# Causal multi-head attention with normalized queries and keys, null keys, residual

A Trainium2 kernel in Tile, and a series of changes to it. Each change is traced through the code, then its result is given.

The kernel normalizes 128-row token tiles, projects keys, values and queries with split high and low fp16 operands, and runs causal attention with a row maximum before the final projection. Work is traced by Python generators: four `Stream` objects issue matmuls in order of `due()`, and `Flow` objects, whose waits are counted down on every 800 ns `tick`, normalize, load and evacuate PSUM. Each projection group accumulates in one of two `pj` slots, and its evacuation passes through a `kqv` tile, for keys and queries after `qn` and `sq` tiles, before a store to DRAM scratch. While `early[0]` is true, the pool `wst` (`wp`) holds weight staging and half of the working tiles; it closes when the guard stream starts, and `pk` and `pp` open in its place. From then on `_Queue` chains the ScalarE and GpSimd instructions in program order, while the framework supplies all other ordering from tile accesses and slots.

## The inputs

The reference program's inputs, by name, type and shape:

~~~text
L0_attn_x: float32 [8, 1024, 512]
L0_attn_norm_g: float32 [512]
L0_attn_norm_b: float32 [512]
L0_attn_Wq: float32 [512, 1024]
L0_attn_Wkv: float32 [512, 2048]
L0_attn_q_scale: float32 [64]
L0_attn_k_scale: float32 [64]
L0_attn_null_kv: float32 [16, 4, 64]
L0_attn_Wout: float32 [1024, 512]
L0_ffn_attn_mask: bool [2048, 2048]
L0_ffn_Wg: float32 [512, 16]
L0_ffn_Wq: float32 [16, 512, 64]
L0_ffn_bq: float32 [16, 64]
L0_ffn_Wkv: float32 [16, 512, 128]
L0_ffn_bkv: float32 [16, 128]
L0_ffn_Wo: float32 [16, 64, 512]
L0_ffn_bo: float32 [512]
L0_ffn_ln_g: float32 [512]
L0_ffn_ln_b: float32 [512]
~~~

## The kernel

This version passes the check below.

~~~python
import collections
import contextlib
import math
import numpy as np
import concourse.bass as bass
import concourse.tile as tile
from concourse import mybir
from concourse._compat import with_exitstack
F32 = mybir.dt.float32
F16 = mybir.dt.float16
BF16 = mybir.dt.bfloat16
AF = mybir.ActivationFunctionType
ALU = mybir.AluOpType
AX = mybir.AxisListType
PSUM = bass.MemoryType.PSUM
DRAM = bass.MemoryType.DRAM
EPS = 1e-5
H = 16
DH = 64
N = 1024
D = 512
NQB = N // 128
NPAIR = H // 2
SX = 256.0
SZ = 8.0
SW = 256.0
SK = 16.0
SV = 16.0
LOGSP = 9.0 * math.log(2.0)
BIG = -1.0e30
NBUF = 4
PB = 4
PFB = 3
OFB = 2
KQB = 4
QNB = 3
SKEW = 3
GLEAD = 2
PLEAD = 3
FLAG = 2
GAP = 2
FBURST = 0.2
SLOT = 0.8
POOL_LO = {(1, 2)}
AUG0 = 111
U = (0, 50, 0, 0, 0, 0)
SSA = (0, 0)
EB = 3
NULLW = 60
G0 = 0
AH = 2
VP = (0, 0)
NL = (0, 0)
EA = (1, 1, 1, 1)
EGAP = 2
EPIN = 0
ELAG = 2
PIN = ["scalar", "gpsimd"]
def _slopes():
    start = 2.0 ** (-2.0 ** (-(math.log2(H) - 3)))
    return np.array([start * start**i for i in range(H)], dtype=np.float32)
def shape_constants():
    tok = np.arange(N)
    kaug = np.zeros((64, N), np.float32)
    kaugn = np.zeros((64, 2), np.float32)
    qaug = np.zeros((H, 17, N), np.float32)
    s = _slopes() * np.float32(256.0)
    hi = s.astype(np.float16).astype(np.float32)
    lo = s - hi
    for r in range(NQB):
        for half in range(2):
            row = 47 + 2 * r + half
            kaug[row] = (tok - 128 * r) / 16.0
            kaugn[row] = (np.array([-2, -1]) - 128 * r) / 16.0
            qaug[:, row - 47] = np.where(tok[None, :] // 128 == r, (lo if half else hi)[:, None], 0.0)
    kaug[63] = SK
    kaugn[63] = SK
    kaugn = np.tile(kaugn[:, None, :], (1, H, 1)).reshape(64, 2 * H)
    pick = np.zeros((128, NQB), np.float32)
    for row in range(128):
        if (row % 64) < 48:
            pick[row, (row % 16) // 2] = 1.0
    return {
        "kaug": kaug.astype(np.float16),
        "kaugn": kaugn.astype(np.float16),
        "qaug": qaug.astype(np.float16),
        "pick": pick.astype(np.float16),
    }
class _Queue:
    def __init__(self, tc, eng):
        self.tc, self.eng, self.last, self.on = tc, eng, None, True
    def __getattr__(self, name):
        f = getattr(self.eng, name)
        if not callable(f):
            return f
        def call(*a, **k):
            r = f(*a, **k)
            ins = getattr(r, "ins", None)
            if ins is not None:
                if self.last is not None and self.on:
                    self.tc.add_manual_dep(
                        ins, self.last,
                        mybir.DependencyInfo(mybir.DependencyClass.NoSync, mybir.DependencyReason.DATA),
                        reason="program order")
                self.last = ins.name
            return r
        return call
class InOrder:
    def __init__(self, tc, names):
        self._nc = tc.nc
        for n in names:
            setattr(self, n, _Queue(tc, getattr(tc.nc, n)))
    def __getattr__(self, name):
        return getattr(self._nc, name)
@with_exitstack
def attention_block(ctx, tc, x, norm_g, norm_b, Wq, Wkv, q_scale, k_scale, null_kv, Wout, ln_g, ln_b,
                    kaug, kaugn, qaug, pick, out):
    nc = InOrder(tc, PIN)
    for q in PIN:
        getattr(nc, q).on = bool(EPIN)
    B = x.shape[0]
    const = ctx.enter_context(tc.tile_pool(name="const", bufs=1))
    pa = ctx.enter_context(tc.tile_pool(name="pa", bufs=2))
    pn = ctx.enter_context(tc.tile_pool(name="pn", bufs=2))
    sm = ctx.enter_context(tc.tile_pool(name="sm", bufs=4))
    dr = ctx.enter_context(tc.tile_pool(name="dr", bufs=1, space=DRAM))
    ps_p = ctx.enter_context(tc.tile_pool(name="ps_p", bufs=2, space=PSUM))
    ps_g = ctx.enter_context(tc.tile_pool(name="ps_g", bufs=2, space=PSUM))
    ps_s = ctx.enter_context(tc.tile_pool(name="ps_s", bufs=2, space=PSUM))
    ps_o = ctx.enter_context(tc.tile_pool(name="ps_o", bufs=2, space=PSUM))
    flows = []
    gap = [EGAP]
    early = [True]
    sent = collections.Counter()
    class Flow:
        def __init__(self, gen):
            self.gen, self.wait, self.done = gen, 1, False
            flows.append(self)
        def step(self):
            w = next(self.gen, None)
            if w is None:
                self.done = True
                flows.remove(self)
            else:
                self.wait = w
        def finish(self):
            while not self.done:
                self.step()
    def tick():
        for f in list(flows):
            f.wait -= 1
            if f.wait <= 0 and not f.done:
                f.step()
    def urgent(i):
        return tc.high_priority(U[i]) if U[i] and (early[0] or i < 4) else contextlib.nullcontext()
    def cost(n):
        return max(27.0, n / 2.4) + 3.0
    def fl(ap):
        return ap.rearrange("p a b -> p (a b)")
    nc.scalar.preload_act_table_set("natural_log_exp_and_others")
    def rows(ap, width, name):
        t = const.tile([128, width], F32, name=name)
        nc.sync.dma_start(t, ap.unsqueeze(0).to_broadcast([128, width]))
        return t
    ident = const.tile([128, 128], BF16, name="ident")
    nc.gpsimd.memset(ident, 0.0)
    nc.gpsimd.affine_select(out=ident, in_=ident, pattern=[[-1, 128]], compare_op=ALU.not_equal,
                            fill=1.0, base=0, channel_multiplier=1)
    upper = const.tile([128, 128], BF16, name="upper")
    nc.gpsimd.memset(upper, BIG)
    nc.gpsimd.affine_select(out=upper, in_=upper, pattern=[[1, 128]], compare_op=ALU.is_gt,
                            fill=0.0, base=0, channel_multiplier=-1)
    gmask = const.tile([128, N], BF16, name="gmask")
    nc.gpsimd.memset(gmask[:, : N - 128], 0.0)
    nc.gpsimd.tensor_copy(gmask[:, N - 128 :], upper)
    def rsqrt(v, width, gain, tag, box):
        y = sm.tile([128, width], F32, name=tag + "y", tag=tag + "y")
        nc.scalar.activation(y, v, AF.Ln)
        nc.scalar.activation(y, y, AF.Exp, scale=-0.5)
        yield gap[0]
        t = sm.tile([128, width], F32, name=tag + "t", tag=tag + "t")
        nc.gpsimd.tensor_tensor(t, y, y, ALU.mult)
        nc.gpsimd.tensor_tensor(t, t, v, ALU.mult)
        nc.gpsimd.tensor_scalar(t, t, -0.5 * gain, 1.5 * gain, ALU.mult, ALU.add)
        nc.gpsimd.tensor_tensor(y, y, t, ALU.mult)
        box.append(y)
        yield gap[0]
    def weight(rows_, cols, name):
        return tuple(const.tile([128, rows_ // 128, cols], F16, name=name + x) for x in "hl")
    def split_weight(w, pool, src, cols, o, chunks, ahead):
        for c in chunks:
            st = pool.tile([128, 512], F32, name="wst", tag="wst", bufs=7)
            nc.sync.dma_start(st, src[c * 128 : (c + 1) * 128, cols])
            ahead.append((w, c, o, st))
    def split_chunk(w, c, o, st, eng):
        hi, lo = w[0][:, c, o : o + 512], w[1][:, c, o : o + 512]
        nc.scalar.activation(hi, st, AF.Copy, scale=SW)
        eng.scalar_tensor_tensor(lo, st, SW, hi, ALU.mult, ALU.subtract)
    wk, wv, wq = weight(D, 1024, "wk"), weight(D, 1024, "wv"), weight(D, 1024, "wq")
    wo = weight(1024, D, "wo")
    def nulls():
        nkv = null_kv.rearrange("h (n s) d -> s (h n) d", s=2)
        nk = wp.tile([32, DH], F32, name="nk", tag="nk", bufs=2)
        nc.sync.dma_start(nk, nkv[0])
        nsq = wp.tile([32, DH], F32, name="nsq", tag="nsq", bufs=1)
        yield 4
        nc.vector.tensor_mul(nsq, nk, nk)
        nss = sm.tile([128, 1], F32, name="nss", tag="nss")
        nc.vector.memset(nss, 1.0)
        nc.vector.tensor_reduce(nss[:32], nsq, AX.X, ALU.add)
        nc.vector.tensor_scalar_max(nss, nss, 1e-24)
        box = []
        yield from rsqrt(nss, 1, SK, "n", box)
        nrn = box[0]
        nc.vector.tensor_scalar(nk, nk, nrn[:32, 0:1], None, ALU.mult)
        nkf = wp.tile([32, 2, DH], F16, name="nkf", tag="nkf", bufs=1)
        nc.vector.tensor_copy(nkf[:, 0], nk)
        nc.vector.tensor_tensor(nkf[:, 1], nk, nkf[:, 0], ALU.subtract)
        yield 1
        nc.sync.dma_start_transpose(kan.unsqueeze(1), fl(nkf))
        yield 4
        nc.sync.dma_start(kbn[0:64], kan[0:64])
        nc.sync.dma_start(kbn[64:128], kaugn)
        nv = wp.tile([32, DH], F32, name="nv", tag="nk", bufs=2)
        nc.sync.dma_start(nv, nkv[1])
        nvf = wp.tile([32, 2, 65], F16, name="nvf", tag="nvf", bufs=1)
        yield 4
        nc.scalar.activation(nvf[:, 0, 0:64], nv, AF.Copy, scale=SV)
        nc.vector.scalar_tensor_tensor(nvf[:, 1, 0:64], nv, SV, nvf[:, 0, 0:64], ALU.mult, ALU.subtract)
        nc.vector.memset(nvf[:, 0, 64:65], 1.0)
        nc.vector.memset(nvf[:, 1, 64:65], 0.0)
        yield 2
        nvd = dr.tile([32, 2, 65], F16, name="nvd")
        nc.sync.dma_start(nvd, nvf)
        yield 4
        nvs = nvd.rearrange("(p e n) s d -> e s n p d", e=2, n=2)
        nvz = dr.tile([2, 4, NQB, 2, NPAIR, 65], F16, name="nvz")
        zero = wp.tile([16, NPAIR * 65], F16, name="zero", tag="zero", bufs=1)
        nc.vector.memset(zero, 0.0)
        for e in range(2):
            for part, s in ((0, 0), (1, 0), (2, 1)):
                for i in range(2):
                    nc.sync.dma_start(nvz[e, part, :, i], nvs[e, s, i].unsqueeze(0).to_broadcast([NQB, NPAIR, 65]))
            nc.sync.dma_start(nvz[e, 3].rearrange("q n p d -> (q n) (p d)"), zero)
        yield 6
        nvr = wp.tile([128, NPAIR, 65], F16, name="nvr", tag="nvr", bufs=1)
        nc.sync.dma_start(nvr, nvz.rearrange("e s q n p d -> (e s q n) p d"))
        pickt = const.tile([128, NQB], F16, name="pickt")
        nc.sync.dma_start(pickt, pick)
        yield 6
        for pr in range(NPAIR):
            nc.gpsimd.tensor_tensor(vsel[:, pr], nvr[:, pr].unsqueeze(1).to_broadcast([128, NQB, 65]),
                                    pickt.unsqueeze(2).to_broadcast([128, NQB, 65]), ALU.mult)
            yield 2
    kan = const.tile([128, 2 * H], F16, name="kan")
    kbn = const.tile([128, 2 * H], F16, name="kbn")
    vsel = const.tile([128, NPAIR, NQB, 65], F16, name="vsel")
    qscr = [dr.tile([N, H * 128], F16, name=f"qscr{b}") for b in range(B)]
    kscr = [dr.tile([N, H * 128], F16, name=f"kscr{b}") for b in range(B)]
    vscr = [dr.tile([N, H * 129], F16, name=f"vscr{b}") for b in range(B)]
    oscr = [dr.tile([N, NPAIR * 256], F16, name=f"oscr{b}") for b in range(B)]
    base = [dr.tile([N, D], F32, name=f"base{b}") for b in range(B)]
    nts = {}
    def norm_stats(v, tag):
        st = sm.tile([128, nc.vector.BN_STATS_DIM], F32, name=tag + "st", tag=tag + "st")
        nc.vector.bn_stats(st, v)
        mv = sm.tile([128, nc.vector.BN_AGGR_DIM], F32, name=tag + "mv", tag=tag + "mv")
        nc.vector.bn_aggr(mv, st)
        ve = sm.tile([128, 1], F32, name=tag + "ve", tag=tag + "ve")
        nc.vector.tensor_scalar_add(ve, mv[:, 1:2], EPS)
        return mv, ve
    def normalize(T, pl, lag):
        b, tt = divmod(T, NQB)
        rs = slice(tt * 128, (tt + 1) * 128)
        xt = pl.tile([128, D], F32, name="xt", tag="xt")
        nc.sync.dma_start(xt, x[b, rs])
        yield 4
        mv1, ve = norm_stats(xt, "l1")
        yield 1
        r1 = []
        yield from rsqrt(ve, 1, 1.0, "l1", r1)
        xn = pl.tile([128, D], F32, name="xn", tag="xn", bufs=1)
        nc.vector.tensor_scalar(xn, xt, mv1[:, 0:1], r1[0][:, 0:1], ALU.subtract, ALU.mult)
        mv2, ve = norm_stats(xn, "l2")
        yield 1
        nat = pl.tile([128, 4, D], F16, name="nat", tag="nat", bufs=1)
        nc.scalar.activation(nat[:, 0], xn, AF.Copy, scale=SX)
        r2 = []
        yield from rsqrt(ve, 1, 1.0, "l2", r2)
        z = pl.tile([128, D], F32, name="z", tag="z")
        nc.vector.tensor_scalar(z, xn, mv2[:, 0:1], r2[0][:, 0:1], ALU.subtract, ALU.mult)
        (nc.gpsimd if NL[not early[0]] else nc.vector).scalar_tensor_tensor(
            nat[:, 1], xn, SX, nat[:, 0], ALU.mult, ALU.subtract)
        yield lag
        zg = pl.tile([128, D], F32, name="zg", tag="zg", bufs=1)
        eng = nc.vector if early[0] and EA[0] else nc.gpsimd
        eng.tensor_tensor(zg, z, gz, ALU.mult)
        yield lag
        eng.tensor_tensor(zg, zg, bz, ALU.add)
        yield lag
        nc.scalar.copy(nat[:, 2], zg)
        yield 1
        (nc.gpsimd if NL[not early[0]] else nc.vector).tensor_tensor(nat[:, 3], zg, nat[:, 2], ALU.subtract)
        yield 1 + 2 * NL[not early[0]]
        nt = pl.tile([128, 16, 128], F16, name="nt", tag="nt")
        nc.sync.dma_start_transpose(nt, fl(nat))
        nts[T] = nt
        yield 1
        nc.gpsimd.tensor_tensor(z, z, gl, ALU.mult)
        yield lag
        nc.gpsimd.tensor_tensor(z, z, bl, ALU.add)
        yield lag
        nc.gpsimd.tensor_tensor(z, z, xt, ALU.add)
        yield 2
        nc.sync.dma_start(base[b][rs], z)
    turn = [0]
    def room(tag, bufs, shape, dt):
        turn[0] += 1
        pool = wp if early[0] and turn[0] // 2 % 2 else pn
        return pool.tile(shape, dt, name=tag, tag=tag, bufs=EB if pool is wp else bufs)
    def normed(p, floor, gain, tag, box):
        qn = room("qn", QNB, [128, 8, DH], F32)
        with urgent(0):
            nc.scalar.copy(fl(qn), p)
        sq = pn.tile([128, 8, DH], F32, name="sq", tag="sq", bufs=1)
        ss = sm.tile([128, 8], F32, name=tag + "ss", tag=tag + "ss")
        if SSA[not early[0]]:
            for i in range(8):
                nc.scalar.activation(sq[:, i], qn[:, i], AF.Square, accum_out=ss[:, i : i + 1])
                if i % 4 == 3:
                    yield 1
        else:
            nc.scalar.activation(sq, qn, AF.Square)
            yield gap[0]
            nc.vector.tensor_reduce(ss, sq, AX.X, ALU.add)
        nc.vector.tensor_scalar_max(ss, ss, floor)
        yield gap[0]
        rn = []
        yield from rsqrt(ss, 8, gain, tag, rn)
        nc.vector.tensor_tensor(qn, qn, rn[0].unsqueeze(2).to_broadcast([128, 8, DH]), ALU.mult)
        box.append(qn)
        yield gap[0]
    def evac_k(p, b, rs, half):
        box = []
        yield from normed(p, (1e-12 * SX * SW) ** 2, SK, "k", box)
        ko = room("kqv", KQB, [128, 8, 129], F16)[:, :, 0:128]
        nc.scalar.copy(ko[:, :, 0:64], box[0])
        yield gap[0]
        eng = nc.vector if early[0] and EA[1] else nc.gpsimd
        eng.tensor_tensor(ko[:, :, 64:128], box[0], ko[:, :, 0:64], ALU.subtract)
        yield gap[0] + 1
        sent["kq", b] += 1
        nc.sync.dma_start(kscr[b][rs, half * 1024 : half * 1024 + 1024].rearrange("p (h d) -> p h d", d=128), ko)
    def evac_q(p, b, rs, half):
        box = []
        yield from normed(p, (1e-12 * SZ * SW) ** 2, 1.0, "q", box)
        qn = box[0]
        eng = nc.vector if early[0] and EA[2] else nc.gpsimd
        eng.tensor_tensor(qn, qn, qks.unsqueeze(1).to_broadcast([128, 8, DH]), ALU.mult)
        yield gap[0] + 1
        qo = room("kqv", KQB, [128, 8, 129], F16)[:, :, 0:128]
        nc.scalar.copy(qo[:, :, 64:128], qn)
        yield gap[0]
        eng = nc.vector if early[0] and EA[3] else nc.gpsimd
        eng.tensor_tensor(qo[:, :, 0:64], qn, qo[:, :, 64:128], ALU.subtract)
        yield gap[0] + 1
        sent["kq", b] += 1
        nc.sync.dma_start(qscr[b][rs, half * 1024 : half * 1024 + 1024].rearrange("p (h d) -> p h d", d=128), qo)
    def evac_v(p, b, rs, half):
        vo = room("kqv", KQB, [128, 8, 129], F16)
        pv = p.rearrange("p (h d) -> p h d", d=DH)
        if VP[not early[0]]:
            vf = room("qn", QNB, [128, 8, DH], F32)
            nc.scalar.activation(vf, pv, AF.Copy, scale=SV / (SX * SW))
            nc.gpsimd.memset(vo[:, :, 128:129], 1.0)
            nc.scalar.copy(vo[:, :, 64:128], vf)
            yield gap[0]
            nc.gpsimd.tensor_tensor(vo[:, :, 0:64], vf, vo[:, :, 64:128], ALU.subtract)
            yield 1
        else:
            with urgent(4):
                nc.scalar.activation(vo[:, :, 64:128], pv, AF.Copy, scale=SV / (SX * SW))
            nc.gpsimd.memset(vo[:, :, 128:129], 1.0)
            yield gap[0] - 1 if early[0] else gap[0]
            with urgent(5):
                nc.vector.scalar_tensor_tensor(vo[:, :, 0:64], pv, SV / (SX * SW), vo[:, :, 64:128], ALU.mult,
                                               ALU.subtract)
        yield gap[0]
        sent["v", b] += 1
        nc.sync.dma_start(vscr[b][rs, half * 8 * 129 : (half + 1) * 8 * 129], fl(vo))
    def project(T):
        b, tt = divmod(T, NQB)
        rs = slice(tt * 128, (tt + 1) * 128)
        nt = nts.pop(T)
        for half in range(2):
            cols = slice(half * 512, half * 512 + 512)
            for w, first, evac in ((wk, 0, evac_k), (wv, 0, evac_v), (wq, 8, evac_q)):
                weights_ready(w, half)
                p = ps_p.tile([128, 512], F32, name="pj", tag="pj")
                for c in range(4):
                    hi, lo = nt[:, first + c], nt[:, first + 4 + c]
                    nc.tensor.matmul(p, hi, w[0][:, c, cols], start=(c == 0), stop=False)
                    yield cost(512)
                    nc.tensor.matmul(p, hi, w[1][:, c, cols], start=False, stop=False)
                    yield cost(512)
                    nc.tensor.matmul(p, lo, w[0][:, c, cols], start=False, stop=(c == 3))
                    if c == 3:
                        Flow(evac(p, b, rs, half))
                    yield cost(512)
    vts, ofs, states, tTs = {}, {}, {}, {}
    attended = [-1]
    def load_head(n):
        b, h = divmod(n, H)
        while attended[0] < n - NBUF or sent["kq", b] < 4 * NQB:
            yield 1
        pr, e = divmod(h, 2)
        cols = slice(h * 128, h * 128 + 128)
        qc = pk.tile([128, N], F16, name="qc", tag="qc")
        nc.sync.dma_start_transpose(qc.unsqueeze(1), qscr[b][:, cols])
        ka = pk.tile([128, N], F16, name="ka", tag="ka")
        nc.sync.dma_start_transpose(ka.unsqueeze(1), kscr[b][:, cols])
        qg, kb = qgs[n % NBUF], kbs[n % NBUF]
        nc.sync.dma_start(qg[AUG0:128], qaug[h])
        yield 3
        nc.sync.dma_start(qg[0:64], qc[64:128])
        nc.sync.dma_start(kb[0:64], ka[0:64])
        states[n] = (ka, kb, qc, qg)
    def load_values(i):
        b, pr = divmod(i, NPAIR)
        while sent["v", b] < 2 * NQB:
            tick()
        vt = pk.tile([128, NQB, 258], F16, name="vt", tag="vt", bufs=2)
        nc.sync.dma_start(vt, vscr[b][:, pr * 258 : (pr + 1) * 258].rearrange("(k p) c -> p k c", p=128))
        vts[i] = vt
    def guard(n):
        b, h = divmod(n, H)
        pr, e = divmod(h, 2)
        ka, kb, qc, qg = states[n]
        sn = ps_g.tile([128, NQB, 2], F32, name="sn", tag="g")
        for qb in range(NQB):
            q = slice(qb * 128, (qb + 1) * 128)
            nc.tensor.matmul(sn[:, qb], qg[:, q], kbn[:, 2 * h : 2 * h + 2], start=True, stop=False)
            nc.tensor.matmul(sn[:, qb], qc[:, q], kan[:, 2 * h : 2 * h + 2], start=False, stop=True)
            if qb % 4 == 3:
                yield 8 * cost(2)
        snf = sm.tile([128, NQB, 2], F32, name="snf", tag="snf")
        m0 = sm.tile([128, NQB], F32, name="m0", tag="m0")
        m1 = sm.tile([128, NQB], F32, name="m1", tag="m1")
        mx = sm.tile([128, NQB], F32, name="mx", tag="mx")
        def null_max():
            nc.vector.tensor_copy(fl(snf), fl(sn))
            nc.vector.tensor_reduce(m0, snf, AX.X, ALU.max)
            yield 1
        Flow(null_max())
        def reduce(g, w, mo, prev, acc):
            junk = pp.tile([128, 512], BF16, name="junk", tag="junk", bufs=1)
            with urgent(1):
                nc.vector.tensor_tensor_reduce(junk[:, :w], g[:, :w], gmask[:, mo : mo + w], 1.0, prev,
                                               ALU.add, ALU.max, acc)
            yield 1
        for qb in range(NQB):
            q = slice(qb * 128, (qb + 1) * 128)
            prev = m0[:, qb : qb + 1]
            end = 128 * (qb + 1)
            for c0 in range(0, end, 512):
                w = min(512, end - c0)
                g = ps_g.tile([128, 512], F32, name="g", tag="g")
                nc.tensor.matmul(g[:, :w], qg[:, q], kb[:, c0 : c0 + w], start=True, stop=True)
                acc = (mx if c0 + w == end else m1)[:, qb : qb + 1]
                last = Flow(reduce(g, w, N - end + c0, prev, acc))
                prev = acc
                yield cost(w)
        def shift():
            last.finish()
            rt = sm.tile([128, 16, NQB], F16, name="rt", tag="rt", bufs=2)
            nc.vector.tensor_scalar(rt, mx.unsqueeze(1).to_broadcast([128, 16, NQB]), -1.0 / SK, LOGSP,
                                    ALU.mult, ALU.add)
            tn = sm.tile([128, NQB, 2], F32, name="tn", tag="tn", bufs=2)
            nc.vector.scalar_tensor_tensor(tn, rt[:, 0].unsqueeze(2).to_broadcast([128, NQB, 2]), SK, snf,
                                           ALU.mult, ALU.add)
            yield 1
            rT = sm.tile([128, 128], F16, name="rT", tag="rT", bufs=2)
            nc.sync.dma_start_transpose(rT.unsqueeze(1), fl(rt))
            nc.scalar.activation(tn, tn, AF.Exp, scale=1.0 / SK)
            yield 1
            tf = sm.tile([128, 8, 2 * NQB], F16, name="tf", tag="tf", bufs=2)
            tv = fl(tn)
            nc.vector.tensor_copy(tf, tv.unsqueeze(1).to_broadcast([128, 8, 2 * NQB]))
            nc.vector.tensor_tensor(tf[:, 4 * e], tv, tf[:, 4 * e + 1], ALU.subtract)
            yield 2
            nc.sync.dma_start(qg[127:128, :], rT[0:NQB])
            tT = sm.tile([128, 128], F16, name="tT", tag="tT", bufs=4)
            nc.sync.dma_start_transpose(tT.unsqueeze(1), fl(tf))
            tTs[n] = tT
        Flow(shift())
    def attention():
        pend = []
        def weights_of(sc, w, ph, pf, pl, pool):
            nc.scalar.activation(ph[:, :w], sc[:, :w], AF.Exp, scale=1.0 / SK)
            nc.scalar.activation(pf[:, :w], sc[:, :w], AF.Exp, scale=1.0 / SK)
            yield 1
            with urgent(2):
                (nc.gpsimd if pool else nc.vector).tensor_tensor(pl[:, :w], pf[:, :w], ph[:, :w], ALU.subtract)
            yield 1
        def ready(o, of, b, pr, e, s):
            rd = sm.tile([128, 4], F32, name="rd", tag="rd")
            on = pn.tile([128, 4, DH], F32, name="on", tag="on")
            with urgent(3):
                nc.vector.reciprocal(rd, o[:, :, 64])
                nc.vector.tensor_tensor(on, o[:, :, 0:64], rd.unsqueeze(2).to_broadcast([128, 4, DH]), ALU.mult)
            yield gap[0]
            oh = of[:, 4 * s : 4 * s + 4, 0, e]
            nc.scalar.copy(oh, on)
            yield gap[0]
            nc.gpsimd.tensor_tensor(of[:, 4 * s : 4 * s + 4, 1, e], on, oh, ALU.subtract)
            if e == 1 and s == 1:
                yield 2
                dst = oscr[b][:, pr * 256 : (pr + 1) * 256]
                sent["o", b] += 1
                nc.sync.dma_start(dst.rearrange("(q p) c -> p q c", p=128), of.rearrange("p q s e d -> p q (s e d)"))
        def values():
            flow, o, of, n, s, kk, ph, pl, vt = pend.pop(0)
            flow.finish()
            b, h = divmod(n, H)
            pr, e = divmod(h, 2)
            v0 = e * 129
            t = max(0, kk - 4 * s)
            last = kk == 4 * s + 3
            for qb in range(t, 4):
                c = slice(128 * (qb - t), 128 * (qb - t) + 128)
                nc.tensor.matmul(o[:, qb, 0:65], ph[:, c], vt[:, kk, v0 + 64 : v0 + 129], start=False, stop=False)
                nc.tensor.matmul(o[:, qb, 0:64], ph[:, c], vt[:, kk, v0 : v0 + 64], start=False, stop=False)
                nc.tensor.matmul(o[:, qb, 0:65], pl[:, c], vt[:, kk, v0 + 64 : v0 + 129], start=False,
                                 stop=last and qb == 3)
                yield 3 * cost(65)
            if last:
                Flow(ready(o, of, b, pr, e, s))
        for n in range(NS):
            b, h = divmod(n, H)
            pr, e = divmod(h, 2)
            while n not in tTs:
                yield None
            ka, kb, qc, qg = states.pop(n)
            vt = vts[n // 2]
            tT = tTs.pop(n)
            nr = slice(64 * e, 64 * e + 64)
            if e == 0:
                ofs[b, pr] = pn.tile([128, NQB, 2, 2, DH], F16, name="of", tag="of", bufs=OFB)
            of = ofs[b, pr]
            for s in range(2):
                o = ps_o.tile([128, 4, 65], F32, name="o", tag="o")
                nc.tensor.matmul(fl(o), tT[nr], vsel[nr, pr, 4 * s : 4 * s + 4].rearrange("p q d -> p (q d)"),
                                 start=True, stop=False)
                yield cost(260)
                for kk in range(4 * s + 4):
                    t = max(0, kk - 4 * s)
                    w = 512 - 128 * t
                    q = slice(512 * s + 128 * t, 512 * s + 512)
                    k = slice(128 * kk, 128 * kk + 128)
                    sc = ps_s.tile([128, 512], F32, name="sc", tag="sc")
                    diag = kk >= 4 * s
                    nc.tensor.matmul(sc[:, :w], kb[:, k], qg[:, q], start=True, stop=False)
                    nc.tensor.matmul(sc[:, :w], ka[:, k], qc[:, q], start=False, stop=not diag)
                    if diag:
                        nc.tensor.matmul(sc[:, :128], upper, ident, start=False, stop=True)
                    ph = pp.tile([128, 512], F16, name="ph", tag="ph")
                    pf = pp.tile([128, 512], F32, name="pf", tag="pf", bufs=PFB)
                    pl = pp.tile([128, 512], F16, name="pl", tag="pl")
                    fw = Flow(weights_of(sc, w, ph, pf, pl, (s, kk) in POOL_LO))
                    pend.append((fw, o, of, n, s, kk, ph, pl, vt))
                    yield 2 * cost(w) + diag * cost(128)
                    if len(pend) > SKEW:
                        yield from values()
                    if e == 0 and s == 0 and kk == 3 and n + 2 < NS:
                        load_values(n // 2 + 1)
            attended[0] = n
        while pend:
            yield from values()
    ots = {}
    def fetch(T):
        b, tt = divmod(T, NQB)
        rs = slice(tt * 128, (tt + 1) * 128)
        ot = pa.tile([128, 16, 128], F16, name="ot", tag="ot")
        nc.sync.dma_start_transpose(ot, oscr[b][rs])
        bs = pa.tile([128, D], F32, name="bs", tag="bs")
        nc.sync.dma_start(bs, base[b][rs])
        ots[T] = ot, bs
    def finish(T):
        b, tt = divmod(T, NQB)
        rs = slice(tt * 128, (tt + 1) * 128)
        while sent["o", b] < NPAIR:
            yield None
        if T not in ots:
            fetch(T)
        ot, bs = ots.pop(T)
        p = ps_p.tile([128, 512], F32, name="pj", tag="pj")
        for c in range(NPAIR):
            nc.tensor.matmul(p, ot[:, 2 * c], wo[0][:, c], start=(c == 0), stop=False)
            nc.tensor.matmul(p, ot[:, 2 * c], wo[1][:, c], start=False, stop=False)
            yield 2 * cost(512)
            nc.tensor.matmul(p, ot[:, 2 * c + 1], wo[0][:, c], start=False, stop=(c == NPAIR - 1))
            if c == 3 and T + 1 < NT and (T + 1) % NQB:
                fetch(T + 1)
            if c == NPAIR - 1:
                Flow(store(p, bs, b, rs))
            yield cost(512)
    def store(p, bs, b, rs):
        nc.vector.scalar_tensor_tensor(bs, p, 1.0 / (SV * SW), bs, ALU.mult, ALU.add)
        yield 1
        nc.sync.dma_start(out[b, rs], bs)
    NT, NS = B * NQB, B * H
    ahead = []
    split_done = set()
    def split_next():
        w, c, o, st = ahead.pop(0)
        split_chunk(w, c, o, st, nc.vector)
        split_done.add((id(w), c, o))
    def weights_ready(w, half):
        while (id(w), 3, half * 512) not in split_done:
            while len(split_plan) and len(ahead) < 6:
                split_plan.pop(0)()
            split_next()
            tick()
    split_plan = []
    wst = tc.tile_pool(name="wst", bufs=2)
    wp = wst.__enter__()
    for half in range(2):
        for w, src, c0 in ((wk, Wkv, 0), (wv, Wkv, 1024), (wq, Wq, 0)):
            for c in range(4):
                split_plan.append(lambda w=w, src=src, c0=c0, c=c, half=half: split_weight(
                    w, wp, src, slice(c0 + half * 512, c0 + half * 512 + 512), half * 512, [c], ahead))
    for c in range(8):
        split_plan.append(lambda c=c: split_weight(wo, wp, Wout, slice(0, 512), 0, [c], ahead))
    def pool_of(T):
        return wp if T < NQB and T % 2 else pa
    gz = bz = gl = bl = qks = None
    norms = {T: Flow(normalize(T, pool_of(T), 1)) for T in range(min(AH, NT))}
    for f in norms.values():
        f.step()
    OVER = object()
    class Stream:
        def __init__(self, gen, count, total, per, at, burst=1.0):
            self.gen, self.count, self.total, self.per, self.at, self.burst = gen, count, total, per, at, burst
            self.i, self.spent, self.cur = 0, 0.0, None
        def due(self):
            return self.at + self.per * (self.i + self.burst * min(1.0, self.spent / self.total))
        def step(self):
            if self.cur is None:
                self.cur = self.gen(self.i)
            c = next(self.cur, OVER)
            if c is OVER:
                self.cur, self.spent, self.i = None, 0.0, self.i + 1
                return 0.0
            self.spent += c or 0.0
            return c
        def over(self):
            return self.i >= self.count
    def projection(T):
        while T not in nts:
            tick()
        if T + 1 < NT and T + 1 not in norms:
            norms[T + 1] = Flow(normalize(T + 1, pool_of(T + 1), ELAG if T < NQB else 2))
        for t in range(T + 2, min(T + AH, NT - 1, NQB) + 1):
            if T < NQB and t not in norms:
                norms[t] = Flow(normalize(t, pool_of(t), ELAG))
        return project(T)
    loaded = set()
    def guarded(n):
        for m in (n, n + 1):
            if m < NS and m not in loaded:
                loaded.add(m)
                Flow(load_head(m))
        while n not in states:
            yield None
        if n == 0:
            load_values(0)
            for _ in range(G0):
                yield None
        yield from guard(n)
    per_attn = 2 * 4608 / 2.4 + 24 * 3 + 8 * cost(128) + 2 * cost(260) + 36 * 3 * cost(65)
    per_guard = 4608 / 2.4 + 12 * 3 + 16 * cost(2)
    s_proj = Stream(projection, NT, 72 * cost(512), 2.0, -16.0 - PLEAD)
    s_guard = Stream(guarded, NS, per_guard, 1.0, -GLEAD)
    s_attn = Stream(lambda i: attention(), 1, per_attn * NS, float(NS), 0.0)
    s_out = Stream(finish, NT, 24 * cost(512), 2.0, 16.0 + FLAG, FBURST)
    for _ in range(4):
        split_plan.pop(0)()
    gz = rows(norm_g, D, "gz")
    bz = rows(norm_b, D, "bz")
    gl = rows(ln_g, D, "gl")
    bl = rows(ln_b, D, "bl")
    nc.vector.tensor_scalar_mul(gz, gz, SZ)
    nc.vector.tensor_scalar_mul(bz, bz, SZ)
    qks = rows(q_scale, DH, "qks")
    kss = rows(k_scale, DH, "kss")
    nc.vector.tensor_mul(qks, qks, kss)
    nc.vector.tensor_scalar_mul(qks, qks, 8.0)
    fnull = Flow(nulls())
    fnull.wait = NULLW
    clock, nxt = 0.0, SLOT * 1e3
    pk = pp = None
    streams = [s_attn, s_guard, s_proj, s_out]
    while streams:
        cur = min(streams, key=lambda z: z.due())
        if pk is None and cur is s_guard:
            while split_plan or ahead:
                if split_plan:
                    split_plan.pop(0)()
                split_next()
            fnull.finish()
            gap[0] = GAP
            early[0] = False
            for q in PIN:
                getattr(nc, q).on = True
            wst.__exit__(None, None, None)
            pk = ctx.enter_context(tc.tile_pool(name="pk", bufs=NBUF))
            pp = ctx.enter_context(tc.tile_pool(name="pp", bufs=PB))
            kbs = [pk.tile([128, N], F16, name=f"kb{i}", bufs=1) for i in range(NBUF)]
            qgs = [pk.tile([128, N], F16, name=f"qg{i}", bufs=1) for i in range(NBUF)]
            for i in range(NBUF):
                nc.sync.dma_start(kbs[i][64:128], kaug)
                nc.gpsimd.memset(qgs[i][64:128], 0.0)
        c = cur.step()
        if c is None:
            rest = [z for z in streams if z is not cur]
            cur = min(rest, key=lambda z: z.due()) if rest else cur
            c = cur.step()
            if c is None:
                tick()
                c = 0.0
        clock += c
        while clock >= nxt:
            tick()
            nxt += SLOT * 1e3
            if pk is None and split_plan:
                split_plan.pop(0)()
            if pk is None and ahead:
                split_next()
        streams = [z for z in streams if not z.over()]
    while flows:
        tick()
_INS = {
    "x": "L0_attn_x", "norm_g": "L0_attn_norm_g", "norm_b": "L0_attn_norm_b", "Wq": "L0_attn_Wq",
    "Wkv": "L0_attn_Wkv", "q_scale": "L0_attn_q_scale", "k_scale": "L0_attn_k_scale",
    "null_kv": "L0_attn_null_kv", "Wout": "L0_attn_Wout", "ln_g": "L0_ffn_ln_g", "ln_b": "L0_ffn_ln_b",
}
def kernel(**inputs):
    import concourse.bacc as _bacc
    from concourse.bass_utils import run_bass_kernel_spmd as _run
    nc = _bacc.Bacc("TRN2", target_bir_lowering=False, num_devices=1)
    arrays, args = {}, {}
    given = {k: np.ascontiguousarray(inputs[v]) for k, v in _INS.items()}
    given.update(shape_constants())
    for name, a in given.items():
        arrays[f"in_{name}_dram"] = a
        args[name] = nc.dram_tensor(f"in_{name}_dram", a.shape, mybir.dt.from_np(a.dtype), kind="ExternalInput").ap()
    out = nc.dram_tensor("out_0_dram", given["x"].shape, F32, kind="ExternalOutput").ap()
    with tile.TileContext(nc) as tc:
        attention_block(tc, out=out, **args)
    r = _run(nc, [arrays], core_ids=[0])
    return r.results[0]["out_0_dram"]
~~~

## The check

Each version is built for the chip and then run in the instruction-level simulator with its race detector on. The run must end, and the outputs must be finite and agree with the reference within bounds. A version can fail by a data race (a PSUM bank conflict among them), a semaphore race, a deadlock, NaN or inf, wrong values, a read of memory that it has not written, or a refusal by the build. The simulator fills memory that was never written with NaN and refuses most reads of bytes that still belong to an earlier tile. Tile gives a tile its slot at its first write; tiles of one tag take their slots in the order in which the code first writes them, while other ready work may be reordered; a deadlock over slots is found when the kernel is built.

## Change 1, to the kernel above

~~~diff
--- before.py
+++ after.py
@@ -47,6 +47,7 @@
 SSA = (0, 0)
 EB = 3
 NULLW = 60
+TSP = 1
 G0 = 0
 AH = 2
 VP = (0, 0)
@@ -260,7 +261,7 @@
     vscr = [dr.tile([N, H * 129], F16, name=f"vscr{b}") for b in range(B)]
     oscr = [dr.tile([N, NPAIR * 256], F16, name=f"oscr{b}") for b in range(B)]
     base = [dr.tile([N, D], F32, name=f"base{b}") for b in range(B)]
-    nts = {}
+    nts, ntzs, evacs = {}, {}, []
     def norm_stats(v, tag):
         st = sm.tile([128, nc.vector.BN_STATS_DIM], F32, name=tag + "st", tag=tag + "st")
         nc.vector.bn_stats(st, v)
@@ -287,11 +288,15 @@
         nc.scalar.activation(nat[:, 0], xn, AF.Copy, scale=SX)
         r2 = []
         yield from rsqrt(ve, 1, 1.0, "l2", r2)
+        ntx = pl.tile([128, 8, 128], F16, name="ntx", tag="ntx")
+        ntz = pl.tile([128, 8, 128], F16, name="ntz", tag="ntz")
         z = pl.tile([128, D], F32, name="z", tag="z")
         nc.vector.tensor_scalar(z, xn, mv2[:, 0:1], r2[0][:, 0:1], ALU.subtract, ALU.mult)
         (nc.gpsimd if NL[not early[0]] else nc.vector).scalar_tensor_tensor(
             nat[:, 1], xn, SX, nat[:, 0], ALU.mult, ALU.subtract)
         yield lag
+        nc.sync.dma_start_transpose(ntx, nat[:, 0:2].rearrange("p a b -> p (a b)"))
+        nts[T] = ntx
         zg = pl.tile([128, D], F32, name="zg", tag="zg", bufs=1)
         eng = nc.vector if early[0] and EA[0] else nc.gpsimd
         eng.tensor_tensor(zg, z, gz, ALU.mult)
@@ -302,9 +307,8 @@
         yield 1
         (nc.gpsimd if NL[not early[0]] else nc.vector).tensor_tensor(nat[:, 3], zg, nat[:, 2], ALU.subtract)
         yield 1 + 2 * NL[not early[0]]
-        nt = pl.tile([128, 16, 128], F16, name="nt", tag="nt")
-        nc.sync.dma_start_transpose(nt, fl(nat))
-        nts[T] = nt
+        nc.sync.dma_start_transpose(ntz, nat[:, 2:4].rearrange("p a b -> p (a b)"))
+        ntzs[T] = ntz
         yield 1
         nc.gpsimd.tensor_tensor(z, z, gl, ALU.mult)
         yield lag
@@ -313,10 +317,10 @@
         nc.gpsimd.tensor_tensor(z, z, xt, ALU.add)
         yield 2
         nc.sync.dma_start(base[b][rs], z)
-    turn = [0]
+    turn = collections.Counter()
     def room(tag, bufs, shape, dt):
-        turn[0] += 1
-        pool = wp if early[0] and turn[0] // 2 % 2 else pn
+        turn[tag] += 1
+        pool = wp if early[0] and turn[tag] % 2 else pn
         return pool.tile(shape, dt, name=tag, tag=tag, bufs=EB if pool is wp else bufs)
     def normed(p, floor, gain, tag, box):
         qn = room("qn", QNB, [128, 8, DH], F32)
@@ -391,22 +395,26 @@
     def project(T):
         b, tt = divmod(T, NQB)
         rs = slice(tt * 128, (tt + 1) * 128)
-        nt = nts.pop(T)
-        for half in range(2):
+        for w, half, evac in GROUPS:
             cols = slice(half * 512, half * 512 + 512)
-            for w, first, evac in ((wk, 0, evac_k), (wv, 0, evac_v), (wq, 8, evac_q)):
-                weights_ready(w, half)
-                p = ps_p.tile([128, 512], F32, name="pj", tag="pj")
-                for c in range(4):
-                    hi, lo = nt[:, first + c], nt[:, first + 4 + c]
-                    nc.tensor.matmul(p, hi, w[0][:, c, cols], start=(c == 0), stop=False)
-                    yield cost(512)
-                    nc.tensor.matmul(p, hi, w[1][:, c, cols], start=False, stop=False)
-                    yield cost(512)
-                    nc.tensor.matmul(p, lo, w[0][:, c, cols], start=False, stop=(c == 3))
-                    if c == 3:
-                        Flow(evac(p, b, rs, half))
-                    yield cost(512)
+            if w is wq:
+                while T not in ntzs:
+                    tick()
+            nt = (ntzs if w is wq else nts)[T]
+            weights_ready(w, half)
+            p = ps_p.tile([128, 512], F32, name="pj", tag="pj")
+            for c in range(4):
+                hi, lo = nt[:, c], nt[:, 4 + c]
+                nc.tensor.matmul(p, hi, w[0][:, c, cols], start=(c == 0), stop=False)
+                yield cost(512)
+                nc.tensor.matmul(p, hi, w[1][:, c, cols], start=False, stop=False)
+                yield cost(512)
+                nc.tensor.matmul(p, lo, w[0][:, c, cols], start=False, stop=(c == 3))
+                if c == 3:
+                    evacs.append(Flow(evac(p, b, rs, half)))
+                yield cost(512)
+    GROUPS = [(wk, 0, evac_k), (wv, 0, evac_v), (wk, 1, evac_k), (wv, 1, evac_v), (wq, 0, evac_q), (wq, 1, evac_q)]
+    LATER = [GROUPS[i] for i in (0, 1, 4, 2, 3, 5)]
     vts, ofs, states, tTs = {}, {}, {}, {}
     attended = [-1]
     def load_head(n):
@@ -624,8 +632,9 @@
     split_plan = []
     wst = tc.tile_pool(name="wst", bufs=2)
     wp = wst.__enter__()
-    for half in range(2):
-        for w, src, c0 in ((wk, Wkv, 0), (wv, Wkv, 1024), (wq, Wq, 0)):
+    for w, half, _ in GROUPS:
+        src, c0 = {id(wk): (Wkv, 0), id(wv): (Wkv, 1024), id(wq): (Wq, 0)}[id(w)]
+        if True:
             for c in range(4):
                 split_plan.append(lambda w=w, src=src, c0=c0, c=c, half=half: split_weight(
                     w, wp, src, slice(c0 + half * 512, c0 + half * 512 + 512), half * 512, [c], ahead))
@@ -708,6 +717,8 @@
                     split_plan.pop(0)()
                 split_next()
             fnull.finish()
+            while any(not f.done for f in evacs):
+                tick()
             gap[0] = GAP
             early[0] = False
             for q in PIN:
~~~

This change transposes the two halves of `nat` separately into `ntx` and `ntz`, reorders the projection groups, alternates pools per tag in `room`, and drains `evacs` before `wst` closes. Two things are to be checked: whether each group's matmuls read the `ntx` or `ntz` of their own token tile, and whether no `kqv` first write waits, through `pj` and `qn`, on a later `kqv` tile.

`dma_start_transpose(ntx, ...)` takes `nat[:, 0:2]` as 1,024 columns: blocks 0 to 3 of `ntx` hold `nat[:, 0]`, blocks 4 to 7 `nat[:, 1]`. `ntz` holds `nat[:, 2:4]` likewise. A group reads `nt[:, c]` and `nt[:, 4 + c]` from `(ntzs if w is wq else nts)[T]`, and ticks run until `T` is a key there. Each group reads its own tile's halves.

A tick is 800 ns and a group's 12 matmuls are 2,596 ns. A `pj` slot is wanted again three ticks after its evacuation starts, which reads it in ticks 1 and 2, or 1 and 3 once `early[0]` is false. Two alternating pools with three `qn` slots each return a slot after six calls, 96 matmuls or 25 ticks; `evac_q` last reads `qn` in tick 16. Six `kqv` calls span 19 ticks, and a store follows its first write by five at most.

After the drain `pn` serves alone. A `qn` slot returns after 48 matmuls and 1.33 guard heads, 17 ticks, against a last read 15 ticks after the first write. A `kqv` slot returns after four calls, about eight ticks. Each of these slot waits points to earlier code.

Verdict: it passes the check.

Result: the version passed the check.

## Change 2, on top of change 1

~~~diff
--- before.py
+++ after.py
@@ -53,7 +53,9 @@
 VP = (0, 0)
 NL = (0, 0)
 EA = (1, 1, 1, 1)
-EGAP = 2
+EGAP = 4
+LIFT = 0
+NGAP = 0
 EPIN = 0
 ELAG = 2
 PIN = ["scalar", "gpsimd"]
@@ -134,11 +136,12 @@
     early = [True]
     sent = collections.Counter()
     class Flow:
-        def __init__(self, gen):
-            self.gen, self.wait, self.done = gen, 1, False
+        def __init__(self, gen, lift=0):
+            self.gen, self.wait, self.done, self.lift = gen, 1, False, lift
             flows.append(self)
         def step(self):
-            w = next(self.gen, None)
+            with tc.high_priority(self.lift) if self.lift and early[0] else contextlib.nullcontext():
+                w = next(self.gen, None)
             if w is None:
                 self.done = True
                 flows.remove(self)
@@ -174,18 +177,18 @@
     gmask = const.tile([128, N], BF16, name="gmask")
     nc.gpsimd.memset(gmask[:, : N - 128], 0.0)
     nc.gpsimd.tensor_copy(gmask[:, N - 128 :], upper)
-    def rsqrt(v, width, gain, tag, box):
+    def rsqrt(v, width, gain, tag, box, g=0):
         y = sm.tile([128, width], F32, name=tag + "y", tag=tag + "y")
         nc.scalar.activation(y, v, AF.Ln)
         nc.scalar.activation(y, y, AF.Exp, scale=-0.5)
-        yield gap[0]
+        yield (g if early[0] else 0) or gap[0]
         t = sm.tile([128, width], F32, name=tag + "t", tag=tag + "t")
         nc.gpsimd.tensor_tensor(t, y, y, ALU.mult)
         nc.gpsimd.tensor_tensor(t, t, v, ALU.mult)
         nc.gpsimd.tensor_scalar(t, t, -0.5 * gain, 1.5 * gain, ALU.mult, ALU.add)
         nc.gpsimd.tensor_tensor(y, y, t, ALU.mult)
         box.append(y)
-        yield gap[0]
+        yield (g if early[0] else 0) or gap[0]
     def weight(rows_, cols, name):
         return tuple(const.tile([128, rows_ // 128, cols], F16, name=name + x) for x in "hl")
     def split_weight(w, pool, src, cols, o, chunks, ahead):
@@ -279,7 +282,7 @@
         mv1, ve = norm_stats(xt, "l1")
         yield 1
         r1 = []
-        yield from rsqrt(ve, 1, 1.0, "l1", r1)
+        yield from rsqrt(ve, 1, 1.0, "l1", r1, NGAP)
         xn = pl.tile([128, D], F32, name="xn", tag="xn", bufs=1)
         nc.vector.tensor_scalar(xn, xt, mv1[:, 0:1], r1[0][:, 0:1], ALU.subtract, ALU.mult)
         mv2, ve = norm_stats(xn, "l2")
@@ -287,7 +290,7 @@
         nat = pl.tile([128, 4, D], F16, name="nat", tag="nat", bufs=1)
         nc.scalar.activation(nat[:, 0], xn, AF.Copy, scale=SX)
         r2 = []
-        yield from rsqrt(ve, 1, 1.0, "l2", r2)
+        yield from rsqrt(ve, 1, 1.0, "l2", r2, NGAP)
         ntx = pl.tile([128, 8, 128], F16, name="ntx", tag="ntx")
         ntz = pl.tile([128, 8, 128], F16, name="ntz", tag="ntz")
         z = pl.tile([128, D], F32, name="z", tag="z")
@@ -395,7 +398,7 @@
     def project(T):
         b, tt = divmod(T, NQB)
         rs = slice(tt * 128, (tt + 1) * 128)
-        for w, half, evac in GROUPS:
+        for w, half, evac in GROUPS if T < TSP else LATER:
             cols = slice(half * 512, half * 512 + 512)
             if w is wq:
                 while T not in ntzs:
@@ -668,10 +671,10 @@
         while T not in nts:
             tick()
         if T + 1 < NT and T + 1 not in norms:
-            norms[T + 1] = Flow(normalize(T + 1, pool_of(T + 1), ELAG if T < NQB else 2))
+            norms[T + 1] = Flow(normalize(T + 1, pool_of(T + 1), ELAG if T < NQB else 2), LIFT)
         for t in range(T + 2, min(T + AH, NT - 1, NQB) + 1):
             if T < NQB and t not in norms:
-                norms[t] = Flow(normalize(t, pool_of(t), ELAG))
+                norms[t] = Flow(normalize(t, pool_of(t), ELAG), LIFT)
         return project(T)
     loaded = set()
     def guarded(n):
~~~

This change raises `EGAP` from 2 to 4, runs the groups in `LATER` order from the second token tile on, and adds `LIFT` and `NGAP`, both zero. Two things are to be checked: whether no `kqv` first write waits, through `pj` and `qn`, on a `kqv` tile written after it, and whether the single `sq` slot is always freed without needing the next `sq` write.

With `EGAP = 4`, `evac_k` takes `qn` in tick 1 and `kqv` in tick 21; `evac_q` takes them in ticks 1 and 26; `evac_v` takes `kqv` in tick 1 and reads `pj` again in tick 4. Each pool has three `qn` slots and `room` alternates, so a slot returns after six calls: 108 matmuls, 29 ticks, or 96 matmuls, 25 ticks, where the order switches. The older flow's `kqv` comes at most 25 ticks after its `qn`, and within one tick older flows step first. A group waiting through `pj` and `qn` therefore reaches only `kqv` tiles written earlier. `kqv` slots return after 14 ticks or more, and stores follow first writes by nine at most. After the drain the gap is 2.

The sole reader of `sq` is `nc.vector.tensor_reduce(ss, sq, AX.X, ALU.add)`, in tick 5. The `wq` 0 and `wk` 1 groups are three ticks apart, so the next square can precede that reduce in code. The reduce needs only the written `sq` and one of four `ss` slots, released two token tiles back. VectorE is never chained and ScalarE not yet, so the reduce proceeds and frees `sq`. Afterwards it comes in tick 3, ahead of the next square.

Verdict: it passes the check.

Result: the version passed the check.

## Change 3, on top of change 1

~~~diff
--- before.py
+++ after.py
@@ -395,7 +395,7 @@
     def project(T):
         b, tt = divmod(T, NQB)
         rs = slice(tt * 128, (tt + 1) * 128)
-        for w, half, evac in GROUPS:
+        for w, half, evac in GROUPS if T < TSP else LATER:
             cols = slice(half * 512, half * 512 + 512)
             if w is wq:
                 while T not in ntzs:
@@ -717,8 +717,6 @@
                     split_plan.pop(0)()
                 split_next()
             fnull.finish()
-            while any(not f.done for f in evacs):
-                tick()
             gap[0] = GAP
             early[0] = False
             for q in PIN:
~~~

This change runs the groups in `LATER` order from the second token tile on and removes the loop that ticks until all `evacs` are done before `wst` closes. Two things are to be checked: whether every `qn` and `kqv` tile taken from `wp` has its last use before `wst.__exit__`, and whether no `kqv` first write waits, through `pj` and `qn`, on a later `kqv` tile.

Each token tile makes four `qn` calls, so the `wk` 0 group of `T = 8` makes call 33, odd, in `wp`. `s_guard` is due at -2, which `s_proj` reaches 36 matmuls into that tile. That is 24 matmuls, under nine 800 ns ticks, after this evacuation was created. Its multiply, `ko` copy and subtract use `qn` in ticks 9, 11 and 13, all past `wst.__exit__`.

By then `early[0]` is false, so the subtract goes to `nc.gpsimd`, chained behind `nc.gpsimd.memset(qgs[i][64:128], 0.0)`. Earlier pools hold about 150 KiB and `wst` 53 of the 208 KiB the Trainium skill's SBUF page gives as usable, so `pk`, 40 KiB, reuses bytes of `wst`. The memset waits for that `qn`, the `qn` for the subtract, the subtract for the memset.

GpSimd stops, so `xt` keeps both `pa` slots. The ScalarE chain stops at a copy needing a GpSimd result, both `pj` slots stay unread, the next group finds none, and `bs` stays held behind it. The `kqv` order holds: early `qn` slots return after 25 ticks, past tick 16.

Verdict: it deadlocks.

Result: the version deadlocked.

~~~text
DeadlockException: Deadlock detected!
Tile bs_11709 (needed by I-11710, InstDMACopy from kernel.py::594) is waiting for a slot of tag 'bs' (without tag= or offset=, a tile's tag is its name) of pool 'pa' (bufs=2); all of that tag's slots are held by bs_10682, bs_10785.
Tile xt_3149 (needed by I-3150, InstDMACopy from kernel.py::277) is waiting for a slot of tag 'xt' (without tag= or offset=, a tile's tag is its name) of pool 'pa' (bufs=2); all of that tag's slots are held by xt_2139, xt_2388.
Tile pj_2329 (needed by I-2330, InstMatmult from kernel.py::408) is waiting for a slot of tag 'pj' (without tag= or offset=, a tile's tag is its name) of pool 'ps_p' (bufs=2); all of that tag's slots are held by pj_2263, pj_2295.
If the tiles on a line above must be live at the same time, raise bufs= for their tag or give some of them another tag.
[cut]
~~~
